# A change to a kernel

A Trainium2 kernel in raw Bass. Each change is traced through the code before it is run; then its result is given, and at the end why.

## The inputs

From the reference program:

~~~python
kernel_name = 'mk_decoder_postln_d2_seqx_r4_3f0a8c'
~~~

The reference program's inputs, by name, type and shape:

~~~text
x: float32 [8, 256, 512]
ctx_1024: float32 [8, 256, 256]
fside_BxSx2_0: float32 [8, 256, 2]
mask_BxS2_bf1: bool [8, 256]
L0_attn_Wq: float32 [2048, 512]
L0_attn_Wkv: float32 [256, 512]
L0_attn_Wkvh: float32 [32, 512]
L0_attn_Wg: float32 [32, 512]
L0_attn_Wout: float32 [512, 2048]
L0_xattn_Wq: float32 [512, 512]
L0_xattn_Wkv: float32 [256, 1024]
L0_xattn_Wout: float32 [512, 512]
L0_xattn_bout: float32 [512]
L0_ffn_gate_w: float32 [8, 512]
L0_ffn_w_up: float32 [1408, 512]
L0_ffn_w_gate: float32 [1408, 512]
L0_ffn_w_down: float32 [512, 1408]
L0_ffn_up_A: float32 [8, 16, 512]
L0_ffn_up_B: float32 [8, 1408, 16]
L0_ffn_gate_A: float32 [8, 16, 512]
L0_ffn_gate_B: float32 [8, 1408, 16]
L0_ffn_down_A: float32 [8, 16, 1408]
L0_ffn_down_B: float32 [8, 512, 16]
L1_attn_Wq: float32 [512, 512]
L1_attn_Wk: float32 [512, 128]
L1_attn_Wv: float32 [512, 128]
L1_attn_Wo: float32 [512, 512]
L1_attn_bo: float32 [512]
L1_xattn_Wq: float32 [512, 2048]
L1_xattn_Wk: float32 [256, 1024]
L1_xattn_Wv: float32 [256, 1024]
L1_xattn_Wo: float32 [2048, 512]
L1_ffn_w1: float32 [2048, 512]
L1_ffn_g1: float32 [512]
L1_ffn_w2: float32 [2048, 512]
L1_ffn_g2: float32 [512]
L1_ffn_w3: float32 [512, 2048]
L1_ffn_g3: float32 [2048]
~~~

## The kernel

This version passes the check below. Parts that the changes do not touch are left out, as marked.

~~~python
from contextlib import ExitStack
import numpy as np
import concourse.bass as bass
from concourse import mybir
F32 = mybir.dt.float32
F16 = mybir.dt.float16
BF16 = mybir.dt.bfloat16
U8 = mybir.dt.uint8
U32 = mybir.dt.uint32
ALU = mybir.AluOpType
ACT = mybir.ActivationFunctionType
X_AXIS = mybir.AxisListType.X
P = 128
B = 8
N = 256
NT = N // P
E = 512
# ... lines 18 to 73 left out
def three(pe, out, a_hi, a_lo, b_hi, b_lo, first, last):
    pe.matmul(out, a_hi, b_hi, start=first, stop=False, skip_group_check=True)
    pe.matmul(out, a_hi, b_lo, start=False, stop=False, skip_group_check=True)
    return pe.matmul(out, a_lo, b_hi, start=False, stop=last, skip_group_check=True)
def load_and_split(nc, sc, G, pieces):
# ... lines 79 to 92 left out
    with nc.Block() as block:
# ... lines 94 to 96 left out
        def _(sp):
            for i, (src, hi, lo, p, k, n) in enumerate(flat):
# ... lines 99 to 102 left out
        def _(act):
            for i, (src, hi, lo, p, k, n) in enumerate(flat):
# ... lines 105 to 107 left out
        def _(dve):
            for i, (src, hi, lo, p, k, n) in enumerate(flat):
                dve.wait_ge(hi_done, i + 1)
                dve.tensor_tensor(lo, staged(i, p, k, n), hi, ALU.subtract).then_inc(lo_done, 1)
class Lasting:
    def __init__(self, nc, stack):
        self.nc, self.stack = nc, stack
    def sem(self, name):
        return self.stack.enter_context(self.nc.semaphore(name))
class Feed:
    def __init__(self, sc, name, stage, items, thr=None, mask=None, first=None):
        self.stage, self.items, self.ring, self.thr, self.mask = stage, items, stage.shape[1], thr, mask
        self.first, self.alone = first, first.shape[1] if first is not None else 0
        self.landed = [sc.sem(f"{name}_landed{i}") for i in range(self.alone + self.ring)]
        self.high_done, self.done = sc.sem(f"{name}_high"), sc.sem(f"{name}_done")
        self.masked = sc.sem(f"{name}_masked") if mask is not None else None
        self.signed = sc.sem(f"{name}_signed") if mask is not None else None
        self.fetched = self.high_at = self.low_at = self.masks = self.signs = 0
        self.highs = [sum(k in ("split", "sign") for k, *_ in items[:i + 1]) for i in range(len(items))]
    def staged(self, i):
        src = self.items[i][1]
        p, k, n = src.shape
        if i < self.alone:
            return self.first[0:p, i, 0:k * n].rearrange("p (k n) -> p k n", k=k)
        return self.stage[0:p, (i - self.alone) % self.ring, 0:k * n].rearrange("p (k n) -> p k n", k=k)
    def arrival(self, i):
        if i < self.alone:
            return self.landed[i], 16
        turn, slot = divmod(i - self.alone, self.ring)
# ... lines 137 to 158 left out
    def low(self, dve, n):
        for i in range(self.low_at, self.low_at + n):
            kind, src, hi, lo = self.items[i]
            raw = self.staged(i)
            if kind == "sum":
                self.has_landed(dve, i)
                last = dve.tensor_reduce(lo, raw.rearrange("p k (a n) -> p (k a) n", n=256), X_AXIS, ALU.add,
# ... lines 166 to 202 left out
def x_low(dve, b, s, xT, banks):
    for n in range(NT if b < B else 0):
        after(dve, s.x_hi, b, n + 1)
        at = slice(n * P, (n + 1) * P)
        dve.tensor_tensor(xT[1][:, :, at], banks[n][:, :].rearrange("p (k t) -> p k t", k=KE), xT[0][:, :, at],
                          ALU.subtract).then_inc(s.x_lo.handle, 1)
def x_counters(sc, s):
    s.x_turned = sc.counter("x_turned", NT)
    s.x_hi = sc.counter("x_hi", NT)
    s.x_lo = sc.counter("x_lo", NT)
def add_and_norm(dve, s, b, n, y, y_ready, G, steps, scale=None):
    add_and_measure(dve, s, b, n, y, y_ready, G, steps, scale)
    normalize(dve, s, b, n, G)
def add_and_measure(dve, s, b, n, y, y_ready, G, steps, scale=None):
# ... lines 217 to 219 left out
    if scale is None:
# ... lines 221 to 241 left out
def attn0(nc, G, W):
    H, D = 16, 128
    QC = 4
    HC = H // QC
    NPB = 3
    AT_X, AT_KV, AT_GATES, AT_KVH = (-14, -14), -12, -10, -6
# ... lines 248 to 250 left out
    FIRST, LAST = AT_X[0], (B - 1) * H + NORM + 3
    with Scope(nc, "a0", G.low) as sc:
# ... lines 253 to 257 left out
        qT = [sc.sb(f"qT{i}", [P, H, N], F16) for i in range(2)]
        kT = [sc.sb(f"kT{i}", [P, H, N], F16) for i in range(2)]
        oT = qT
# ... lines 261 to 274 left out
        kvh = sc.sb("kvh", [2 * H, N], F32)
        kvh_t = sc.sb("kvh_t", [P, 2, NT, 2 * H], F32)
        prob_at = sc.at
        prob = sc.sb("prob", [P, NPB, NT, N], F32)
        sums = sc.sb("sums", [P, NPB, NT], F32)
        inv = sc.sb("inv", [P, NPB, NT], F32)
        negmax = sc.sb("negmax", [P, NPB, NT], F32)
        pT = [sc.sb(f"pT{i}", [P, 2, NT, N], F16) for i in range(2)]
        tables = Tables(nc, sc, G, W, G.c0.rope, prob_at)
        own = Feed(sc, "own", place(nc, "a0_ring", [P, 4, 1024], F32, TOP - 5 * 4096),
                   split_pieces(kt_view(W["L0_attn_WkvT"]), wkv[0], wkv[1], KE, 2 * D)
                   + split_pieces(kt_view(W["L0_attn_WhT"]), wgh[0], wgh[1], KE, 4 * H)
                   + split_pieces(kt_view(W["L0_attn_WqT"]), wq[0], wq[1], 2, E)
                   + split_pieces(kt_view(W["L0_attn_WoutT"]), wo[0], wo[1], 2, E))
# ... lines 289 to 296 stand in the diff
        s.g_act, s.g_copied, s.g_sum, s.g_exp = sc.sem("g_act"), sc.sem("g_copied"), sc.sem("g_sum"), sc.sem("g_exp")
        s.kvh_ready, s.kvh_t_ready = sc.sem("kvh_ready"), sc.sem("kvh_t_ready")
        s.q_parts, s.q_ready, s.kh_ready = sc.sem("q_parts"), sc.sem("q_ready"), sc.sem("kh_ready")
        s.q_hi, s.q_lo = sc.sem("q_hi"), sc.sem("q_lo")
        s.t_ready, s.t_hi, s.t_lo = sc.sem("t_ready"), sc.sem("t_hi"), sc.sem("t_lo")
        s.s_ready, s.m_ready, s.e_ready, s.i_ready = (
            sc.sem("s_ready"), sc.sem("m_ready"), sc.sem("e_ready"), sc.sem("i_ready"))
# ... lines 304 to 308 left out
        def due(t, places, shift=0):
            out = []
            for i, at in enumerate(places):
                b, rest = divmod(t - shift - at, H)
                if rest == 0 and 0 <= b < B:
                    out.append((b, i))
            return out
        def head(t, lag):
            return t - lag if 0 <= t - lag < B * H else None
        def turns(t):
            out = [("k", b, i) for b, i in due(t, AT_K)]
            if head(t, TURN_P) is not None:
# ... lines 321 to 338 stand in the diff
            return ap.rearrange("p (h d) -> p h d", h=HC)
        def heads2(ap):
            return ap.rearrange("p (h n) -> p h n", h=2)
        with nc.Block() as block:
            @block.sync
            def _(sp):
# ... lines 345 to 364 left out
            def _(pool):
                def add_q(b, j):
                    no = 8 * b + j
                    pool.wait_ge(s.q_parts, no + 1)
                    pool.tensor_tensor(q_rot[:, no % 2, :], q_cos[:, :], q_sin[:, :], ALU.add).then_inc(s.q_ready, 1)
                def low_q(b, j):
                    no = 8 * b + j
                    pool.wait_ge(s.q_hi, no + 1)
                    pool.tensor_tensor(qT[1][:, 2 * j:2 * j + 2, :], heads2(q_rot[:, no % 2, :]),
                                       qT[0][:, 2 * j:2 * j + 2, :], ALU.subtract).then_inc(s.q_lo, 1)
                def head_keys(b, j):
                    c, n = divmod(j, NT)
                    no = 8 * b + j
# ... lines 378 to 380 left out
                    if no >= 2:
                        before = divmod(no - 2, 8)
                        pool.wait_ge(s.t_ready, turn_no["k", before[0], before[1]] + 1)
                    pool.tensor_tensor(rows4(kh_rows[:, no % 2, :]),
# ... lines 385 to 387 left out
                def weigh(a):
                    r = a % NPB
                    pool.wait_ge(s.i_ready, a + 1)
                    pool.tensor_tensor(prob[:, r, 0, 0:P], prob[:, r, 0, 0:P], inv[:, r, 0:1].broadcast_to([P, P]),
                                       ALU.mult)
                    pool.tensor_tensor(prob[:, r, 1, :], prob[:, r, 1, :], inv[:, r, 1:2].broadcast_to([P, N]), ALU.mult)\
# ... lines 394 to 398 left out
                for t in range(FIRST, LAST):
                    for b, j in due(t, AT_K, -1):
                        head_keys(b, j)
                    if head(t, 1) is not None:
                        weigh(head(t, 1))
                    for b, j in due(t, AT_Q, SPLIT_Q):
                        low_q(b, j)
                    for b, j in due(t, AT_Q):
                        add_q(b, j)
                    for b, n in due(t, (NORM, NORM)):
                        rstd(b, n)
            @block.tensor
            def _(pe):
                def turn(key, blocks):
                    no = turn_no[key]
                    if no >= 2:
                        pe.wait_ge(s.t_lo, no - 1)
# ... lines 416 to 418 left out
                def turn_k(b, j):
                    no = 8 * b + j
                    pe.wait_ge(s.kh_ready, no + 1)
                    T = turn_bank(("k", b, j))
                    turn(("k", b, j), [(T[:, i * P:(i + 1) * P], kh_rows[:, no % 2, i * P:(i + 1) * P])
                                       for i in range(HC)])
                def turn_p(a):
                    key = ("p", *divmod(a, H))
                    T, pr = turn_bank(key), prob[:, a % NPB, :, :]
                    pe.wait_ge(s.p_ready, a + 1)
                    turn(key, [(T[:, 0:P], pr[:, 0, 0:P]), (T[:, P:2 * P], pr[:, 1, 0:P]),
# ... lines 430 to 437 stand in the diff
                    pe.wait_ge(x_in[b], 16)
                    for k in range(KE):
                        last = pe.transpose(bank(key)[:, k * P:(k + 1) * P], G.x[:, b * NT + n, k * P:(k + 1) * P],
                                            G.ident[:, :])
                    last.then_inc(s.x_ready, 1)
                def keys_values(b):
                    key, r = ("kv", b, 0), b % 2
                    pe.wait_ge(s.x_lo, NT * (b + 1))
                    make_free(key)
                    if b == 0:
                        pe.wait_ge(own.done, 1)
                    for n in range(NT):
                        rows = slice(n * P, (n + 1) * P)
                        for k in range(KE):
                            last = three(pe, bank(key)[:, n * 2 * D:(n + 1) * 2 * D], xT[0][:, r, k, rows],
                                         xT[1][:, r, k, rows], wkv[0][:, k, :], wkv[1][:, k, :], k == 0, k == KE - 1)
                    last.then_inc(s.x_ready, 1)
                def gates(b):
                    key, r = ("gates", b, 0), b % 2
                    make_free(key)
                    if b == 0:
                        pe.wait_ge(own.done, 2)
                    for i in range(2):
                        at = slice(i * 2 * H, (i + 1) * 2 * H)
                        for k in range(KE):
                            last = three(pe, bank(key)[0:2 * H, i * N:(i + 1) * N], wgh[0][:, k, at], wgh[1][:, k, at],
                                         xT[0][:, r, k, :], xT[1][:, r, k, :], k == 0, k == KE - 1)
                    last.then_inc(s.x_ready, 1)
                def turn_kvh(b):
                    key = ("kvh", b, 0)
                    pe.wait_ge(s.kvh_ready, b + 1)
                    make_free(key)
                    for n in range(NT):
                        last = pe.transpose(bank(key)[:, n * 2 * H:(n + 1) * 2 * H], kvh[:, n * P:(n + 1) * P],
                                            G.ident[0:2 * H, 0:2 * H])
                    last.then_inc(s.x_ready, 1)
                def queries(b, j):
                    key, r = ("q", b, j), b % 2
                    make_free(key)
                    if b == 0 and j % 2 == 0:
                        pe.wait_ge(own.done, 2 + 2 * (j // 2 + 1))
                    for i in range(2):
                        cols = slice((2 * j + i) * D, (2 * j + i + 1) * D)
                        for k in range(KE):
                            last = three(pe, bank(key)[:, i * N:(i + 1) * N], wq[0][:, k, cols], wq[1][:, k, cols],
                                         xT[0][:, r, k, :], xT[1][:, r, k, :], k == 0, k == KE - 1)
# ... lines 484 to 491 stand in the diff
                    if h % 2 == 0:
                        pe.wait_ge(s.q_lo, 8 * b + h // 2 + 1)
                    for n in range(NT):
                        w = (n + 1) * P
                        three(pe, S[:, n * N:n * N + w], qT[0][:, h, n * P:(n + 1) * P], qT[1][:, h, n * P:(n + 1) * P],
                              kT[0][:, h, 0:w], kT[1][:, h, 0:w], True, False)
                        last = pe.matmul(S[:, n * N + w - P:n * N + w], G.ident_b[:, :], G.causal[:, :],
                                         start=False, stop=True, skip_group_check=True)
                    last.then_inc(s.s_ready, 1)
                def pv(a):
                    b, h = divmod(a, H)
                    if a:
                        pe.wait_ge(s.o_lo, a)
                    pe.wait_ge(s.t_lo, turn_no["p", b, h] + 1)
                    for m in range(NT):
                        cols = slice(m * P, N)
                        last = three(pe, O[:, cols], v[0][:, b % 2, m, :], v[1][:, b % 2, m, :],
                                     pT[0][:, a % 2, m, cols], pT[1][:, a % 2, m, cols], m == 0, m == NT - 1)
                    last.then_inc(s.o_ready, 1)
                def project(a):
                    b, h = divmod(a, H)
# ... lines 513 to 515 left out
                    for n in range(NT):
                        if h == 0 and b:
                            pe.wait_ge(s.y_read, NT * (b - 1) + n + 1)
                        last = three(pe, Y[n][:, :], oT[0][:, h, n * P:(n + 1) * P], oT[1][:, h, n * P:(n + 1) * P],
# ... lines 520 to 522 left out
                for t in range(FIRST, LAST):
                    if head(t, 0) is not None:
                        scores(head(t, 0))
                    for b, j in due(t, AT_K):
                        turn_k(b, j)
                    for lag in (WO + 1, WO):
                        if t % 2 == 0 and head(t, lag) is not None:
                            project(head(t, lag))
                    if head(t, TURN_P) is not None:
                        turn_p(head(t, TURN_P))
                    for b, n in due(t, AT_X):
                        turn_x(b, n)
                    for b, _ in due(t, (AT_KV,)):
                        keys_values(b)
                    for b, _ in due(t, (AT_GATES,)):
                        gates(b)
                    for b, _ in due(t, (AT_KVH,)):
                        turn_kvh(b)
                    for b, j in due(t, AT_Q):
                        queries(b, j)
                    if head(t, PV) is not None:
                        pv(head(t, PV))
            @block.scalar
            def _(act):
# ... lines 547 to 549 left out
                def hi_p(a):
                    b, h = divmod(a, H)
                    T = turn_bank(("p", b, h))
                    act.wait_ge(s.t_ready, turn_no["p", b, h] + 1)
                    if a >= 2:
                        act.wait_ge(s.o_ready, a - 1)
                    for m in range(NT):
                        last = act.mul(pT[0][:, a % 2, m, m * P:N], T[:, m * N + m * P:(m + 1) * N],
# ... lines 558 to 564 stand in the diff
                    act.activation(prob[:, r, 0, 0:P], S[:, 0:P], ACT.Exp, bias=negmax[:, r, 0:1],
                                   accum_out=sums[:, r, 0:1])
                    act.activation(prob[:, r, 1, :], S[:, N:2 * N], ACT.Exp, bias=negmax[:, r, 1:2],
                                   accum_out=sums[:, r, 1:2]).then_inc(s.e_ready, 1)
                def hi_o(a):
# ... lines 570 to 576 stand in the diff
                        c, n = divmod(j, NT)
                        turned(("k", b, j), kT[0][:, c * HC:(c + 1) * HC, n * P:(n + 1) * P])
                    if head(t, 0) is not None:
                        expo(head(t, 0))
                    for b, _ in due(t, (AT_GATES,), 2):
                        act.wait_ge(s.g_sum, b + 1)
                        act.activation(g_fac[:, :], g_cum[:, 0:N], ACT.Exp).then_inc(s.g_exp, 1)
                    if head(t, TURN_P) is not None:
                        hi_p(head(t, TURN_P))
                    for b, j in due(t, AT_Q, SPLIT_Q):
                        no = 8 * b + j
                        act.wait_ge(s.q_ready, no + 1)
                        act.copy(qT[0][:, 2 * j:2 * j + 2, :], heads2(q_rot[:, no % 2, :])).then_inc(s.q_hi, 1)
                    for b, n in due(t, AT_X):
# ... lines 591 to 593 left out
                    for b, _ in due(t, (AT_KV,)):
                        ps = made(("kv", b, 0))[:, :].rearrange("p (n d) -> p n d", n=NT)
                        act.copy(v[0][:, b % 2, :, :], ps[:, :, D:2 * D]).then_inc(s.v_hi, 1)
                    for b, _ in due(t, (AT_GATES,)):
                        ps = made(("gates", b, 0))
# ... lines 599 to 602 left out
                        act.activation(g_abs[:, :], g_abs[:, :], ACT.Exp, scale=-1.0).then_inc(s.g_act, 1)
                        act.wait_ge(s.g_act, 3 * b + 2)
                        act.activation(g_log[:, :], g_abs[:, :], ACT.Ln, bias=1.0).then_inc(s.g_act, 1)
                    if head(t, PV) is not None:
                        hi_o(head(t, PV))
# ... lines 608 to 612 left out
            def _(dve):
                dve.memset(g_cum[:, 0:1], 0.0)
                chained = [0]
                def step(ins):
                    chained[0] += 1
                    ins.then_inc(s.chain, 1)
                    dve.wait_ge(s.chain, chained[0])
                def low(key, out_lo, out_hi):
                    dve.wait_ge(s.t_hi, turn_no[key] + 1)
# ... lines 622 to 628 stand in the diff
                    dve.tensor_reduce(negmax[:, r, 0:1], S[:, 0:P], X_AXIS, ALU.max, negate=True)
                    dve.tensor_reduce(negmax[:, r, 1:2], S[:, N:2 * N], X_AXIS, ALU.max, negate=True)\
                        .then_inc(s.m_ready, 1)
                def invert(a):
                    dve.wait_ge(s.e_ready, a + 1)
                    if a >= NPB:
                        dve.wait_ge(s.p_ready, a - NPB + 1)
                    dve.reciprocal(inv[:, a % NPB, :], sums[:, a % NPB, :]).then_inc(s.i_ready, 1)
                def lo_p(a):
                    b, h = divmod(a, H)
                    T, r = turn_bank(("p", b, h)), a % 2
# ... lines 640 to 643 left out
                                                        ALU.mult, ALU.subtract)
                    last.then_inc(s.t_lo, 1)
                def lo_o(a):
                    dve.wait_ge(s.o_hi, a + 1)
                    dve.tensor_tensor(oT[1][:, a % H, :], O[:, 0:N], oT[0][:, a % H, :], ALU.subtract)\
# ... lines 649 to 655 stand in the diff
                    dve.tensor_tensor(cos, ps, rope_q[:, 0:1, :].broadcast_to([P, 2, N]), ALU.mult)
                    dve.tensor_tensor(sin[0:half], ps[half:D], rope_q[half:D, 1:2, :].broadcast_to([half, 2, N]), ALU.mult)
                    dve.tensor_tensor(sin[half:D], ps[0:half], rope_q[0:half, 1:2, :].broadcast_to([half, 2, N]), ALU.mult)\
                        .then_inc(s.q_parts, 1)
                def rotate_k(b):
                    ps = bank(("kv", b, 0))[:, :].rearrange("p (n d) -> p n d", n=NT)
# ... lines 662 to 669 left out
                    dve.tensor_tensor(k_part[:, 1, :, D // 2:D], ps[:, :, 0:D // 2], rope_k[:, 1, :, D // 2:D], ALU.mult)\
                        .then_inc(s.k_parts, 1)
                    dve.wait_ge(s.k_parts, b + 1)
# ... lines 673 to 676 left out
                def add_y(b, n):
                    dve.wait_ge(s.y_ready, NT * b + n + 1)
                    dve.tensor_tensor(G.r[:, n, :], Y[n][:, :], G.x[:, b * NT + n, :], ALU.add).then_inc(s.y_read, 1)
# ... lines 680 to 689 left out
                for t in range(FIRST, LAST):
                    if head(t, 0) is not None:
                        rowmax(head(t, 0))
                    for b, j in due(t, AT_K):
                        c, n = divmod(j, NT)
                        at = (slice(None), slice(c * HC, (c + 1) * HC), slice(n * P, (n + 1) * P))
                        low(("k", b, j), kT[1][at], kT[0][at])
                    if head(t, 1) is not None:
                        invert(head(t, 1))
                    for b, _ in due(t, (AT_GATES,), 1):
                        dve.wait_ge(s.g_act, 3 * b + 3)
                        dve.wait_ge(s.g_copied, b + 1)
# ... lines 702 to 705 left out
                    for b, _ in due(t, (AT_GATES,), 3):
                        dve.wait_ge(s.g_exp, b + 1)
                        step(dve.tensor_tensor(g_fac[:, :], g_raw[:, 0, :], g_fac[:, :], ALU.mult))
                        dve.tensor_tensor_scan(kvh[:, :], G.ones[0:2 * H, :], g_fac[:, :], 0.0, ALU.mult, ALU.add)\
                            .then_inc(s.kvh_ready, 1)
                    if head(t, TURN_P) is not None:
                        lo_p(head(t, TURN_P))
                    for b, n in due(t, (NORM - 1, NORM - 1)):
                        add_y(b, n)
                    for b, n in due(t, AT_X):
                        dve.wait_ge(s.x_hi, NT * b + n + 1)
                        at = slice(n * P, (n + 1) * P)
                        dve.tensor_tensor(xT[1][:, b % 2, :, at],
                                          bank(("x", b, n))[:, :].rearrange("p (k t) -> p k t", k=KE),
                                          xT[0][:, b % 2, :, at], ALU.subtract).then_inc(s.x_lo, 1)
                    for b, _ in due(t, (AT_KV,)):
                        rotate_k(b)
                    for b, _ in due(t, (AT_GATES,)):
                        dve.wait_ge(s.g_act, 3 * b + 1)
# ... lines 725 to 731 stand in the diff
                        rotate_q(b, j)
                    if head(t, PV) is not None:
                        lo_o(head(t, PV))
                    if t in OWN:
                        own.low(dve, OWN[t])
# ... lines 737 to 740 left out
                    for b, n in due(t, (NORM, NORM)):
                        measure(b, n)
                    for b, n in due(t, (NORM + 1, NORM + 1)):
                        normal(b, n)
class Tables:
    TWO_PI_HI, TWO_PI_LO = 6.28125, 2 * np.pi - 6.28125
    ROUND = float(1.5 * 2 ** 23)
    def __init__(self, nc, lasting, G, W, rope, at):
# ... lines 749 to 752 left out
        self.ang, self.turns, self.trig = (place(nc, f"tab_{name}", [P, 2, B * NT, 8], F32, at + 128 + 1024 * i)
                                           for i, name in enumerate(("ang", "turns", "trig")))
# ... lines 755 to 790 left out
def small_attention(nc, G, W, tag, H, D, KVH, causal, from_ctx, bias_dram, at, w, low, fed=None):
# ... lines 792 to 795 left out
    VW = D + 1
    NG = 4
    GH = H // NG
    GB = GH // HB
    NPX, NPH = 3, 6
    NV = 2 if from_ctx else 3
    PIECES = 3 if causal else 2
    EW = 3 * P if causal else 2 * N
# ... lines 804 to 807 left out
    with Scope(nc, tag, low) as sc:
        wq, wkv, wo = w.wq, w.wkv, w.wo
        cT, rope, own = (w.cT, w.rope, w.feed) if from_ctx else (None, None, None)
        bias = sc.sb("bias", [P, E], F32)
# ... lines 812 to 819 left out
        prob = sc.sb("prob", [P, NPX, EW], F32)
# ... lines 821 to 826 left out
        SB, ST, OB, PB = G.psS, G.psT, G.psO, G.psP
# ... lines 828 to 839 left out
        kv_kinds = (("k", 0), ("k", 1), ("v", 0), ("v", 1)) if from_ctx else (("kv", 0), ("kv", 1))
# ... lines 841 to 844 left out
        def pieces_at(t):
            i, slot = divmod(t, H)
            out = []
            for kind, n in (("x", 0), ("x", 1), *kv_kinds, ("q", 0), ("q", 1)):
                b, rest = divmod(t - at[f"{kind}{n}"], H)
                if rest == 0 and 0 <= b + 1 < B:
                    out.append((kind, b + 1, n))
            for j, place in enumerate(at["sk"]):
                b, rest = divmod(t - place, H)
                if rest == 0 and 0 <= b + 1 < B:
                    out.append(("sk", b + 1, j))
            for g in range(NG):
                b, rest = divmod(t - at["peak"] - g * GH, H)
# ... lines 858 to 864 left out
        def feeds(t):
            return feed is not None and t >= 0 and t % 6 == 3 and t // 6 < len(feed.items)
        def own_pieces(t):
            return (3, 1, 1, 1, 1, 1, 1, 1)[t - FIRST] if own is not None and t - FIRST < 8 else 0
        def needs_weights(pe, kind, b):
            if own is None:
# ... lines 871 to 879 left out
        use, freed, hi_at, v_at = {}, [], {}, {}
        freed_by = {"act": 0, "dve": 0}
        for t in range(FIRST, LAST):
            for kind, b, n in pieces_at(t):
# ... lines 884 to 887 left out
                if kind in ("x", "o", "v", "kv") or (kind == "q" and not from_ctx):
# ... lines 889 to 893 left out
        def peak_head(t):
            b, h = divmod(t - at["S"], H)
            return (b + 1, h) if 0 <= b + 1 < B else None
        def pv_head(t):
            b, h = divmod(t - at["PV"], H)
# ... lines 899 to 901 left out
        def round_p(eng, copy, c):
# ... lines 903 to 905 left out
            copy(pT[0][:, c % NPH, :], prob[:, c % NPX, :]).then_inc(p_high(c)[0], 1)
        def unit(b, kind, n):
            return 4 * b + (0 if kind == "k" else 2) + n
        def last_sk(b, kind):
            return max(use["sk", b, j] for j, u in enumerate(sk_uses) if u[0] == kind)
        with nc.Block() as block:
            @block.sync
            def _(sp):
                sp.dma_start(bias[:, :], bias_dram.rearrange("(a n) -> a n", a=1).broadcast_to([P, E]))\
# ... lines 915 to 925 left out
            def _(pool):
# ... lines 927 to 946 left out
                def low_p(c):
                    pool.wait_ge(*p_high(c))
                    pool.tensor_tensor(pT[1][:, c % NPH, :], prob[:, c % NPX, :], pT[0][:, c % NPH, :], ALU.subtract)\
                        .then_inc(s.p_lo, 1)
                pool.wait_ge(s.landed, 16)
                for t in range(FIRST, LAST):
# ... lines 953 to 961 left out
                    for kind, b, n in pieces_at(t - 1):
                        if kind == "o":
                            if b:
                                pool.wait_ge(s.x_done, NT * (b - 1) + n + 1)
                            pool.tensor_tensor(G.r[:, n, :], G.x[:, b * NT + n, :], bias[:, :], ALU.add)\
# ... lines 967 to 973 left out
            def _(pe):
                def project(b, kind, n):
                    K = KE if kind == "q" or not from_ctx else KSRC
                    w = wq if kind == "q" else wkv
                    cols = {"q": slice(0, E), "k": slice(0, KW), "v": slice(KW, 2 * KW), "kv": slice(0, 2 * KW)}[kind]
                    if kind in ("q", "kv"):
# ... lines 980 to 984 left out
                    for k in range(K):
                        last = three(pe, out, a[0][:, k, rows], a[1][:, k, rows], w[0][:, k, cols], w[1][:, k, cols],
# ... lines 987 to 993 left out
                def turn_stack(b, j):
# ... lines 995 to 999 left out
                    else:
                        pe.wait_ge(*is_free("q" if kind == "q" else "kv", b, n))
                    st = q_stack[:, b % 2, n, :, :, :] if kind == "q" else k_stack[:, n, :, :, :]
                    flat = st.rearrange("p h a d -> p (h a d)")
                    bank = bank_of("sk", b, j)[:, :].bitcast(F16)
                    for i in range(nb):
                        last = pe.transpose(bank[:, i * P:(i + 1) * P], flat[:, (b0 + i) * P:(b0 + i + 1) * P],
                                            G.ident_h[:, :])
                    last.then_inc(s.bank_ready, 1)
                def turn_peaks(b, g):
                    pe.wait_ge(s.slot_done, NG * b + g + 1)
                    bank = bank_of("peak", b, g)[:, :].bitcast(F16)
                    for i in range(GB):
                        for n in range(NT):
                            flat = q_stack[:, b % 2, n, :, :, :].rearrange("p h a d -> p (h a d)")
                            last = pe.transpose(bank[:, (i * NT + n) * P:(i * NT + n + 1) * P],
# ... lines 1016 to 1023 left out
                def output(b, n):
                    pe.wait_ge(*is_free("o", b, n))
                    for k in range(KE):
                        last = three(pe, bank_of("y", b, n)[:, :], oT[0][:, k, n * P:(n + 1) * P],
# ... lines 1028 to 1032 left out
                def scores(b, h):
# ... lines 1034 to 1039 left out
                    S, first = SB[a % 2], 0
                    for n in range(NT):
                        w = (n + 1) * P if causal else N
                        last = pe.matmul(S[:, first:first + w], qS[:, b % 2, h // HB, n * P:(n + 1) * P],
                                         kS[:, b % 2, k_of(h), 0:w], start=True, stop=not causal,
                                         skip_group_check=True)
                        if causal:
                            last = pe.matmul(S[:, first + w - P:first + w], G.ident_b[:, :], G.causal[:, :],
                                             start=False, stop=True, skip_group_check=True)
                        first += w
                    last.then_inc(s.s_ready, 1)
                def scores_turned(b, h):
# ... lines 1052 to 1056 left out
                    S = ST[c % 2]
                    for m in range(NT):
                        q0 = m * P if causal else 0
                        out = S[:, m * N:m * N + N - q0]
                        last = pe.matmul(out, kS[:, b % 2, k_of(h), m * P:(m + 1) * P], qS[:, b % 2, h // HB, q0:N],
                                         start=True, stop=not causal, skip_group_check=True)
                        if causal:
                            last = pe.matmul(S[:, m * N:m * N + P], G.causal[:, :], G.ident_b[:, :],
                                             start=False, stop=True, skip_group_check=True)
                    last.then_inc(s.st_ready, 1)
                def pv(b, h):
# ... lines 1068 to 1070 left out
                    if h == 0:
                        pe.wait_ge(*is_free("v" if from_ctx else "kv", b, NT - 1))
                    if h % GH == 0 and j >= 2:
                        pe.wait_ge(s.rows_done, j - 1)
                    for n in range(NT):
                        out = OB[j % 2][:, (n * GH + h % GH) * VW:(n * GH + h % GH + 1) * VW]
                        ms = range(n + 1 if causal else NT)
# ... lines 1078 to 1121 left out
            def _(act):
                def expo(b, h):
# ... lines 1124 to 1127 left out
                    act.activation(prob[:, c % NPX, :], ST[c % 2][:, 0:EW], ACT.Exp).then_inc(s.e_done, 1)
# ... lines 1129 to 1144 left out
                for t in range(FIRST, LAST):
                    if own_pieces(t):
                        own.high(act, own_pieces(t))
                    for kind, b, n in pieces_at(t - 1):
                        rows = slice(n * P, (n + 1) * P)
                        turned_stack = kind == "sk" and frees_bank(kind, n) == "act"
                        if kind in ("x", "o", "v", "kv", "peak") or turned_stack or (kind == "q" and not from_ctx):
                            bank = bank_of(kind, b, n)
                            act.wait_ge(s.bank_ready, use[kind, b, n] + 1)
                        if kind in ("x", "o"):
                            if kind == "x" and b:
                                act.wait_ge(s.bank_ready, use["q" if from_ctx else "kv", b - 1, NT - 1] + 1)
# ... lines 1157 to 1162 left out
                        elif kind == "v":
                            value(b, n, bank[:, 0:KW]).then_inc(s.hi_done, 1)
                        elif kind == "kv":
                            k_stack_is_free(b)
                            stack_hi(b, "k", n, bank[:, 0:KW], 1.0).then_inc(s.hi_done, 1)
                            value(b, n, bank[:, KW:2 * KW]).then_inc(s.v_done, 1)
                        elif kind == "q" and not from_ctx:
                            q_stack_is_free(b)
                            stack_hi(b, "q", n, bank[:, :], SCALE).then_inc(s.hi_done, 1)
# ... lines 1172 to 1193 left out
            def _(dve):
# ... lines 1195 to 1199 left out
                def rowmax(b, h):
                    a = b * H + h
                    dve.wait_ge(s.s_ready, a + 1)
                    S = SB[a % 2][:, 0:EW].rearrange("p (r m) -> p r m", r=PIECES)
                    dve.tensor_reduce(peak[:, h, :], S, X_AXIS, ALU.max).then_inc(s.m_done, 1)
# ... lines 1205 to 1235 left out
                def low(b, kind, n):
                    bank = bank_of(kind, b, n)
# ... lines 1238 to 1256 left out
                def rows_of(b, g):
                    j = NG * b + g
                    dve.wait_ge(s.pv_done, b * H + (g + 1) * GH)
                    O = OB[j % 2][:, 0:NT * GH * VW].rearrange("p (n h d) -> p n h d", n=NT, h=GH)
                    if j:
                        dve.wait_ge(s.rows_done, j)
                    dve.reciprocal(inv[:, :, :], O[:, :, :, D]).then_inc(s.inv_ready, 1)
# ... lines 1264 to 1331 left out
def ffn0(nc, G, W):
# ... lines 1333 to 1337 left out
    with Scope(nc, "f0", G.f0.end) as sc:
# ... lines 1339 to 1372 left out
        Z, Y = G.psO[1], G.psT
# ... lines 1374 to 1689 left out
def xattn1(nc, G, W):
    H, KVH, D = 16, 8, 128
    NS, NPB = 2, 3
    SCALE = float(1.0 / np.sqrt(np.float32(D)))
    with Scope(nc, "c1", G.low, G.c1_at) as sc:
# ... lines 1695 to 1699 left out
        qT = pair("qT", [P, H, N])
# ... lines 1701 to 1705 left out
        negmax = sc.sb("negmax", [P, NPB, NT], F32)
# ... lines 1707 to 1717 left out
        prob = up.sb("prob", [P, NPB, NT, N], F32)
# ... lines 1719 to 1747 left out
        s.e_ready = sc.counter("e_ready", H)
# ... lines 1749 to 1758 left out
        SB, Y = G.psS, G.psP
        PR = [G.psO[0], G.psO[1], G.psP[0], G.psP[1]]
        with nc.Block() as block:
# ... lines 1762 to 1794 left out
            def _(pe):
# ... lines 1796 to 1801 left out
                for b in range(B):
# ... lines 1803 to 1836 left out
                    def scores(h):
                        if h >= NS:
                            after(pe, s.m_ready, b, h - NS + 1)
                        S, hk = SB[h % NS], h // 2
# ... lines 1841 to 1883 left out
            def _(act):
                x_high(act, 0, s, xT, G.psS)
                for b in range(B):
# ... lines 1887 to 1904 left out
                    if b == B - 1:
                        act.wait_ge(w_step, 5)
                        act.activation(logs[:, 0, :], s_mean[:, :], ACT.Ln, bias=1.0)
                        act.activation(logs[:, 1, :], s_mean[:, :], ACT.Ln, bias=1.0, scale=-1.0).then_inc(logs_done, 1)
                    def expo(h):
                        after(act, s.m_ready, b, h + 1)
                        r = h % NPB
                        for n in range(NT):
                            last = act.activation(prob[:, r, n, :], prob[:, r, n, :], ACT.Exp, scale=-1.0,
                                                  bias=negmax[:, r, n:n + 1], accum_out=sums[:, r, n:n + 1])
                        last.then_inc(s.e_ready.handle, 1)
# ... lines 1916 to 1921 left out
                    def hi_o(h):
                        after(act, s.o_ready, b, h + 1)
                        act.copy(oT[0][:, h, :], G.psO[h % 2][:, 0:N]).then_inc(s.o_hi.handle, 1)
# ... lines 1925 to 1935 left out
            def _(dve):
# ... lines 1937 to 1947 left out
                for b in range(B):
# ... lines 1949 to 1984 left out
                    def invert(h):
# ... lines 1986 to 1988 left out
                        dve.reciprocal(inv[:, h % NPB, :], sums[:, h % NPB, :]).then_inc(s.i_ready.handle, 1)
# ... lines 1990 to 2026 left out
def ffn1(nc, G, W):
# ... lines 2028 to 2032 left out
    with Scope(nc, "f1", G.low, G.c1_at) as sc:
# ... lines 2034 to 2060 left out
        XT, HT, Y = G.psT[0], [G.psT[1], G.psO[0]], G.psO[1]
# ... lines 2062 to 2073 left out
        with nc.Block() as block:
# ... lines 2075 to 2130 left out
            def _(pe):
                def turn_x(t):
                    if 0 <= t < T:
# ... lines 2134 to 2136 left out
                        bank = XT[:, :].bitcast(F16)
# ... lines 2138 to 2153 left out
                def turn_h(t, g):
                    if 0 <= t < T:
# ... lines 2156 to 2158 left out
                        bank = HT[g][:, :].bitcast(F16)
# ... lines 2160 to 2185 left out
            def _(act):
# ... lines 2187 to 2200 left out
                def round_x(t):
                    if 0 <= t < T:
# ... lines 2203 to 2205 left out
                        for i in range(2):
                            last = act.activation(xg[:, t % 2, i, :], xg[:, t % 2, i, :], ACT.Identity,
                                                  bias=magic[:, 0:1], scale=qx[:, t % 2, i:i + 1])
# ... lines 2209 to 2229 left out
                def round_h(t):
                    if 0 <= t < T:
# ... lines 2232 to 2234 left out
                        for g in range(2):
                            at = slice(g * HID // 2, (g + 1) * HID // 2)
                            rounding(act.activation(hg[:, t % 2, at], hg[:, t % 2, at], ACT.Identity,
                                                    bias=magic[:, 0:1], scale=hs[:, t % 4, 6:7]))
# ... lines 2239 to 2398 left out
def plan_f0(nc, G, W, lasting, first_at, first):
# ... lines 2400 to 2447 left out
    f0.feed = Feed(lasting, "f0_own", place(nc, "f0_ring", [P, 5, 1024], F32, G.a1_at), items,
                   first=place(nc, "f0_first", [P, first, 1024], F32, first_at))
def plan(nc, G):
    G.low = -(-nc.sbuf_base // 32) * 32
    sizes = (("wq", [P, KE, E]), ("wkv", [P, KE, 2 * P]), ("wo", [P, KE, E]))
    G.a1_at = TOP - sum(2 * span(shape, F16) for _, shape in sizes)
    a1 = Scope(nc, "a1", G.a1_at)
    G.a1 = Names()
    G.a1.wq, G.a1.wkv, G.a1.wo = ([a1.sb(f"{name}{i}", shape, F16) for i in range(2)] for name, shape in sizes)
    sizes = (("wq", [P, KE, 2048]), ("wk", [P, KC, 1024]), ("wv", [P, KC, 1024]), ("cT", [P, KC, B * N]))
    G.c1_at = G.a1_at - sum(2 * span(shape, F16) for _, shape in sizes)
    c1 = Scope(nc, "c1", G.c1_at, G.a1_at)
    G.c1 = Names()
    G.c1.wq, G.c1.wk, G.c1.wv, G.c1.cT = ([c1.sb(f"{name}{i}", shape, F16) for i in range(2)] for name, shape in sizes)
    f1 = Scope(nc, "f1", G.c1_at, G.a1_at)
    G.w12 = [f1.sb(f"wq{i}", [P, KE, 2048], F16) for i in range(2)]
    G.w3 = f1.sb("wq2", [P, 16, E], F16)
    G.g12 = f1.sb("g12", [P, 2, E], F32)
    G.g3 = f1.sb("g3", [P, 4 * E], F32)
def build(nc, W, out, layers=6):
    with ExitStack() as stack:
        G = Names()
        G.STAGE, G.NSTAGE = 1024, 14
        def sb(name, shape, dt):
            return stack.enter_context(nc.sbuf_tensor(name, shape, dt))
        G.x = sb("x_all", [P, B * NT, E], F32)
        G.ident = sb("ident", [P, P], F32)
        G.ident_b = sb("ident_b", [P, P], BF16)
        G.ident_h = sb("ident_h", [P, P], F16)
        G.causal = sb("causal", [P, P], BF16)
        G.ones = sb("ones", [P, N], F32)
        G.ones_h = sb("ones_h", [P, P], F16)
        G.minus_half = sb("minus_half", [P, 1], F32)
        G.junk = sb("junk", [P, 1], F32)
        G.r = sb("ln_r", [P, NT, E], F32)
        G.stats = sb("ln_stats", [P, NT, 6], F32)
        G.mv = sb("ln_mv", [P, NT, 2], F32)
        G.ve = sb("ln_ve", [P, NT], F32)
        G.rstd = sb("ln_rstd", [P, NT], F32)
        G.c127 = sb("c127", [P, 3], F32)
        G.thr = sb("thr", [P, 6], F32)
        G.out = out.rearrange("b (n p) e -> p (b n) e", p=P)
# ... lines 2490 to 2493 left out
        bank = lambda name: stack.enter_context(nc.psum_tensor(name, [P, 512], F32))
        G.psS = [bank("psS0"), bank("psS1")]
        G.psT = [bank("psT0"), bank("psT1")]
        G.psO = [bank("psO0"), bank("psO1")]
        G.psP = [bank("psP0"), bank("psP1")]
        const_step = stack.enter_context(nc.semaphore("const_step"))
        with nc.Block() as block:
            @block.gpsimd
            def _(pool):
                pool.memset(G.ident[:, :], 0.0).then_inc(const_step, 1)
                pool.memset(G.causal[:, :], 0.0).then_inc(const_step, 1)
# ... lines 2505 to 2549 left out
~~~

## The check

Each version is built for the chip and then run in the instruction-level simulator with its race detector on. The run must end, and the outputs must be finite and agree with the reference within bounds. A version can fail by a data race, a semaphore race, a deadlock, NaN or inf, wrong values, a read of memory that it has not written, or a refusal by the build. The simulator fills memory that was never written with NaN and refuses most reads of bytes that still belong to an earlier tile.

## Change 1, to the kernel above

~~~diff
--- before.py
+++ after.py
@@ -289,8 +289,8 @@
         NWQ = 2 + 2 * QC
         OWN = dict.fromkeys(range(FIRST + 1, FIRST + 19, 2), 2)
         x_in = [sc.sem(f"x_in{b}") for b in range(B)]
-        S, O, Y = G.psS[0], G.psO[0], G.psP
-        TB, XB = G.psT, [G.psS[1], G.psO[1]]
+        O, Y = G.psO[0], G.psP
+        TB, XB = G.psT, [G.psS[0], G.psS[1], G.psO[1]]
         s = Names()
         s.x_ready, s.x_hi, s.x_lo = sc.sem("x_ready"), sc.sem("x_hi"), sc.sem("x_lo")
         s.v_hi, s.k_parts, s.k_ready = sc.sem("v_hi"), sc.sem("k_parts"), sc.sem("k_ready")
@@ -321,18 +321,20 @@
                 out.append(("p", *divmod(head(t, TURN_P), H)))
             return out
         def uses(t):
-            return ([("x", b, i) for b, i in due(t, AT_X)] + [("kv", b, i) for b, i in due(t, (AT_KV,))]
+            first = [] if head(t, 0) is None else [("s", *divmod(head(t, 0), H))]
+            return (first + [("x", b, i) for b, i in due(t, AT_X)] + [("kv", b, i) for b, i in due(t, (AT_KV,))]
                     + [("gates", b, i) for b, i in due(t, (AT_GATES,))] + [("kvh", b, i) for b, i in due(t, (AT_KVH,))]
                     + [("q", b, i) for b, i in due(t, AT_Q)])
         turn_no = {key: i for i, key in enumerate(k for t in range(FIRST, LAST) for k in turns(t))}
         use_order = [k for t in range(FIRST, LAST) for k in uses(t)]
         use_no = {key: i for i, key in enumerate(use_order)}
+        x_no = {key: i for i, key in enumerate(k for k in use_order if k[0] != "s")}
         def bank_free(no):
             kind, b, i = use_order[no]
-            return {"x": (s.x_lo, NT * b + i + 1), "kv": (s.k_parts, b + 1), "gates": (s.g_copied, b + 1),
+            return {"s": (s.e_ready, b * H + i + 1), "x": (s.x_lo, NT * b + i + 1), "kv": (s.k_parts, b + 1), "gates": (s.g_copied, b + 1),
                     "kvh": (s.kvh_t_ready, b + 1), "q": (s.q_parts, 8 * b + i + 1)}[kind]
         def bank(key):
-            return XB[use_no[key] % 2]
+            return XB[use_no[key] % len(XB)]
         def turn_bank(key):
             return TB[turn_no[key] % 2]
         def rows4(ap):
@@ -430,8 +432,8 @@
                                (T[:, 3 * P:4 * P], pr[:, 1, P:2 * P])])
                 def make_free(key):
                     no = use_no[key]
-                    if no >= 2:
-                        pe.wait_ge(*bank_free(no - 2))
+                    if no >= len(XB):
+                        pe.wait_ge(*bank_free(no - len(XB)))
                 def turn_x(b, n):
                     key = ("x", b, n)
                     make_free(key)
@@ -484,8 +486,8 @@
                     last.then_inc(s.x_ready, 1)
                 def scores(a):
                     b, h = divmod(a, H)
-                    if a:
-                        pe.wait_ge(s.e_ready, a)
+                    make_free(("s", b, h))
+                    S = bank(("s", b, h))
                     if h % HC == 0:
                         c = h // HC
                         pe.wait_ge(s.t_lo, max(turn_no["k", b, NT * c + n] for n in range(NT)) + 1)
@@ -558,7 +560,7 @@
                                        kvh_t[:, b % 2, m, H + h:H + h + 1])
                     last.then_inc(s.t_hi, 1)
                 def expo(a):
-                    r = a % NPB
+                    r, S = a % NPB, bank(("s", *divmod(a, H)))
                     act.wait_ge(s.m_ready, a + 1)
                     if a >= NPB:
                         act.wait_ge(s.t_ready, turn_no[("p", *divmod(a - NPB, H))] + 1)
@@ -570,7 +572,7 @@
                     act.wait_ge(s.o_ready, a + 1)
                     act.copy(oT[0][:, a % H, :], O[:, 0:N]).then_inc(s.o_hi, 1)
                 def made(key):
-                    act.wait_ge(s.x_ready, use_no[key] + 1)
+                    act.wait_ge(s.x_ready, x_no[key] + 1)
                     return bank(key)
                 for t in range(FIRST, LAST):
                     for b, j in due(t, AT_K):
@@ -622,7 +624,7 @@
                     dve.tensor_tensor(out_lo, turn_bank(key)[:, :].rearrange("p (k t) -> p k t", k=HC), out_hi,
                                       ALU.subtract).then_inc(s.t_lo, 1)
                 def rowmax(a):
-                    r = a % NPB
+                    r, S = a % NPB, bank(("s", *divmod(a, H)))
                     dve.wait_ge(s.s_ready, a + 1)
                     if a >= NPB:
                         dve.wait_ge(s.e_ready, a - NPB + 1)
@@ -649,7 +651,7 @@
                         .then_inc(s.o_lo, 1)
                 def rotate_q(b, j):
                     key, no, half = ("q", b, j), 8 * b + j, D // 2
-                    dve.wait_ge(s.x_ready, use_no[key] + 1)
+                    dve.wait_ge(s.x_ready, x_no[key] + 1)
                     if no:
                         dve.wait_ge(s.q_ready, no)
                     ps, cos, sin = heads2(bank(key)[:, :]), heads2(q_cos[:, :]), heads2(q_sin[:, :])
@@ -725,7 +727,7 @@
                         dve.tensor_copy(g_raw[:, :, :], bank(("gates", b, 0))[0:2 * H, :]
                                         .rearrange("p (i t) -> p i t", i=2)).then_inc(s.g_copied, 1)
                     for b, _ in due(t, (AT_KVH,)):
-                        dve.wait_ge(s.x_ready, use_no["kvh", b, 0] + 1)
+                        dve.wait_ge(s.x_ready, x_no["kvh", b, 0] + 1)
                         dve.tensor_copy(kvh_t[:, b % 2, :, :], bank(("kvh", b, 0))[:, 0:NT * 2 * H]
                                         .rearrange("p (n h) -> p n h", n=NT)).then_inc(s.kvh_t_ready, 1)
                     for b, j in due(t, AT_Q):
~~~

### Trace

1. The diff, hunk by hunk.
   - Hunk 1 removes the fixed name `S` (psS[0]) and widens `XB` to psS[0], psS[1], psO[1].
   - Hunk 2 puts `("s", b, h)` first in `uses(t)`, adds `x_no` (the uses without "s"), adds an `e_ready` entry to `bank_free`, and makes `bank` modulo 3.
   - Hunk 3 makes `make_free` look back `len(XB)`, which is 3.
   - Hunk 4: `scores` replaces its `e_ready` wait by `make_free` and binds a local S.
   - Hunks 5 and 7: `expo` and `rowmax` bind S from the same key.
   - Hunks 6, 8 and 9 index the `x_ready` waits with `x_no`.

2. Does the order of `use_order` match the order in which the tensor queue writes the banks? The PE loop at t runs `scores`, `turn_k`, `project`, `turn_p`, `turn_x`, `keys_values`, `gates`, `turn_kvh`, `queries`, `pv`. `turn_k` and `turn_p` use TB, `project` uses psP and `pv` uses psO[0]. The remaining order is s, x, kv, gates, kvh, q, exactly what `uses(t)` lists. Each call handles one key and calls `make_free` once.

3. Do the `x_ready` counts still match? `last.then_inc(s.x_ready, 1)` stands in `turn_x`, `keys_values`, `gates`, `turn_kvh` and `queries`, once each. `scores` increments `s_ready`. So key number k among the non-"s" keys sets `x_ready` to k + 1, which is `x_no[key] + 1`. First trips: x(0,0) is 0, x(0,1) is 1, kv(0) is 2, before any head exists. Once heads run, `use_no` exceeds `x_no`, so a site left on `use_no` would wait for too high a value. Printed sites: `made`, `rotate_q` and the kvh copy, all converted. The x low waits for `x_hi`, and the gates copy for `g_act`. The head of `rotate_k` (lines 662 to 669) is left out. The change does not touch it, and whether it waits on `x_ready` is not visible.

4. Which banks do early uses get? x(0,0) gets psS[0], x(0,1) psS[1], kv(0) psO[1]. Use 3 returns to psS[0] and waits `bank_free(0)`, which is `x_lo >= 1`. Use 4 waits `x_lo >= 2`. Use 5 waits `k_parts >= 1`. Each bank is shared only by uses three apart, and each waits for the one before it, so the chain is complete.

5. Does each release value cover every reader?
   - s: `expo(a)` waits `m_ready >= a + 1`, which follows both reductions of `rowmax(a)`. Its second activation increments `e_ready` to a + 1 = b·H + i + 1. ScalarE is a strict FIFO, as the Trainium skill's TensorE page says of its queue, and the first activation stands before it with no other access following. Both readers are covered.
   - x: DVE waits `x_hi`, so `x_lo` at NT·b + i + 1 covers ACT's copy.
   - gates: DVE waits `g_act >= 3b + 1` after ACT's read, then copies and increments `g_copied`.
   - kvh and q: read by DVE alone; the last read increments.
   - kv: `k_parts` is attached to the last printed read. Where `v_hi` is waited for is in the omitted lines; the release value itself is unchanged.

6. Can DVE and ACT now meet in one bank? Formerly `scores(a+1)` could not start before `expo(a)` ended. Now `scores(a+1)` can run beside `expo(a)`, and `rowmax(1)` beside `expo(0)`. The PSUM page warns that even two reads of one bank and quadrant collide. With s, s the distance is 1, and with s, q, s it is 2: different banks. With s, x, x, s it is 3, the same bank, but then `make_free` waits for `e_ready` of the first s before any write. With s, x, x, q, s it would be 4, and the banks would differ again. An x, kv or q reader in the same bank as an s is likewise separated by that wait.

7. What else did the removed `e_ready >= a` protect?
   - `negmax` slot r: `rowmax` has its own `e_ready >= a - NPB + 1`. For a = 3 that is 1, so slot 0 has been read.
   - `prob` and `sums`: `expo` waits `t_ready` of head a − 3, which follows `p_ready`, `weigh` and `invert`.
   - `kT` rewrites: `turned` waits for the transposes, which PE issues after `scores(t)`, and matmuls complete in program order. The low part follows `t_hi`.
   - `qT` (also `oT`): the q split follows `q_ready`, `q_parts` and `x_ready` of `queries`, later than the scores and projects before it on PE. `hi_o(a)` follows `o_ready(a)`, after `scores(a)`.
   - Reading too early: `scores` keeps its waits on `t_lo` and `q_lo`. Nothing depended on the removed wait alone.

8. Can PE wait on work that needs a later PE instruction? `scores(t)` waits for a use of step t−1 or older. Each release is produced in its own step: x, kv, gates, kvh and q by DVE at that t, s by ACT's `expo`. The new shape would be a wait inside one step. With s_t, x0, x1, q, the q would wait `e_ready >= t + 1`. `expo(t)` needs `rowmax(t)`, which needs `scores(t)`, already issued. It also needs `t_ready` of head t − 3; the old code required that before `scores(t+1)`, so its `turn_p` is at step t or earlier, and `turn_p` precedes `turn_x` and `queries` within a step. ACT's `turned` ahead of `expo` needs `turn_k`, also earlier in the step. No cycle closes.

9. Middle trip for DVE order: at one t it handles x, kv, gates, kvh, q, the same order as PE. Before that, `lo_p` needs ACT's `hi_p`, which needs `turn_p`, issued before all of them. `rotate_q` waits `q_ready >= no`, from an earlier pool `add_q`, which sits behind `weigh(t'-1)` and so `invert`, at the top of a DVE step. `lo_o` follows, and needs `pv`, last on PE. If `queries` waits for an s, `expo` does not depend on that `pv`. The order holds.

10. Accumulation bits in the new bank: each score group opens with `True` per n. The n=0 group is finished when n=1 clears the bank's bits. `keys_values`, `gates` and `queries` also run their groups one after another, so no open group is cut. Score reads cover columns 0:128 and 256:512, both written. Every tile fits one bank.

11. Last trip: for t ≥ 128, `head(t, 0)` is None, so no s key is made, and the `scores`, `expo` and `rowmax` calls have the same guard. Keys ("s", b, h) exist for all 128 heads, so no lookup fails. `S` is used in the printed attention code only in the three functions that now bind it locally. SBUF does not grow.

12. Weighing: no printed line gives a fault. The riskiest new access is a non-score write into the bank just used by a score while ACT may still read it. `pe.wait_ge(*bank_free(no - len(XB)))` with `(s.e_ready, b * H + i + 1)` closes it. The residual doubt is an omitted `x_ready` wait or an omitted use of `S`. The forecast is a pass.

Verdict before the run: it passes the check (chance of passing: 88 in 100).

### Result

The version passed the check. It also gave the right result on a Trainium2 chip.

## Why change 1 passed

A near version failed with a data race:

~~~text
PsumBankConflict: PSUM bank conflict (core 0): DVE READ(psO0) and the earlier PE WRITE(psO0) both use PSUM bank 4, partitions 0-31, and nothing orders them: the earlier instruction is PE instruction #178 and engine DVE is only synchronized with PE instructions through #170.
Prior Instruction I-1244 :  PE Matmult out=[dt.float32@psO0_set+384:[[512, 128], [1, 128]]] in=[dt.bfloat16@causal_set:[[128, 128], [1, 128]], dt.bfloat16@ident_b_set:[[128, 128], [1, 128]]] start_tensor_calc=False stop_tensor_calc=True tile_size=(128, 128) tile_position=(0, 0) 
[cut]
~~~

From that version to this one (the hunks that bear on the fault; 5 others are left out):

~~~diff
--- before.py
+++ after.py
@@ -291,6 +291,5 @@
         x_in = [sc.sem(f"x_in{b}") for b in range(B)]
         O, Y = G.psO[0], G.psP
-        S = [[G.psO[0][:, N + i * P:N + (i + 1) * P], G.psS[0][:, i * N:(i + 1) * N]] for i in range(2)]
-        TB, XB = G.psT, [G.psS[1], G.psO[1]]
+        TB, XB = G.psT, [G.psS[0], G.psS[1], G.psO[1]]
         s = Names()
         s.x_ready, s.x_hi, s.x_lo = sc.sem("x_ready"), sc.sem("x_hi"), sc.sem("x_lo")
@@ -329,10 +329,11 @@
         use_order = [k for t in range(FIRST, LAST) for k in uses(t)]
         use_no = {key: i for i, key in enumerate(use_order)}
+        x_no = {key: i for i, key in enumerate(k for k in use_order if k[0] != "s")}
         def bank_free(no):
             kind, b, i = use_order[no]
-            return {"x": (s.x_lo, NT * b + i + 1), "kv": (s.k_parts, b + 1), "gates": (s.g_copied, b + 1),
+            return {"s": (s.e_ready, b * H + i + 1), "x": (s.x_lo, NT * b + i + 1), "kv": (s.k_parts, b + 1), "gates": (s.g_copied, b + 1),
                     "kvh": (s.kvh_t_ready, b + 1), "q": (s.q_parts, 8 * b + i + 1)}[kind]
         def bank(key):
-            return XB[use_no[key] % 2]
+            return XB[use_no[key] % len(XB)]
         def turn_bank(key):
             return TB[turn_no[key] % 2]
@@ -432,6 +433,6 @@
                 def make_free(key):
                     no = use_no[key]
-                    if no >= 2:
-                        pe.wait_ge(*bank_free(no - 2))
+                    if no >= len(XB):
+                        pe.wait_ge(*bank_free(no - len(XB)))
                 def turn_x(b, n):
                     key = ("x", b, n)
@@ -486,6 +487,6 @@
                 def scores(a):
                     b, h = divmod(a, H)
-                    if a >= 2:
-                        pe.wait_ge(s.e_ready, a - 1)
+                    make_free(("s", b, h))
+                    S = bank(("s", b, h))
                     if h % HC == 0:
                         c = h // HC
@@ -495,8 +496,7 @@
                     for n in range(NT):
                         w = (n + 1) * P
-                        out = S[a % 2][n]
-                        three(pe, out, qT[0][:, h, n * P:(n + 1) * P], qT[1][:, h, n * P:(n + 1) * P],
+                        three(pe, S[:, n * N:n * N + w], qT[0][:, h, n * P:(n + 1) * P], qT[1][:, h, n * P:(n + 1) * P],
                               kT[0][:, h, 0:w], kT[1][:, h, 0:w], True, False)
-                        last = pe.matmul(out[:, w - P:w], G.ident_b[:, :], G.causal[:, :],
+                        last = pe.matmul(S[:, n * N + w - P:n * N + w], G.ident_b[:, :], G.causal[:, :],
                                          start=False, stop=True, skip_group_check=True)
                     last.then_inc(s.s_ready, 1)
@@ -625,10 +625,10 @@
                                       ALU.subtract).then_inc(s.t_lo, 1)
                 def rowmax(a):
-                    r = a % NPB
+                    r, S = a % NPB, bank(("s", *divmod(a, H)))
                     dve.wait_ge(s.s_ready, a + 1)
                     if a >= NPB:
                         dve.wait_ge(s.e_ready, a - NPB + 1)
-                    dve.tensor_reduce(negmax[:, r, 0:1], S[a % 2][0], X_AXIS, ALU.max, negate=True)
-                    dve.tensor_reduce(negmax[:, r, 1:2], S[a % 2][1], X_AXIS, ALU.max, negate=True)\
+                    dve.tensor_reduce(negmax[:, r, 0:1], S[:, 0:P], X_AXIS, ALU.max, negate=True)
+                    dve.tensor_reduce(negmax[:, r, 1:2], S[:, N:2 * N], X_AXIS, ALU.max, negate=True)\
                         .then_inc(s.m_ready, 1)
                 def invert(a):
~~~

Three banks now serve both the scores and the work around them, so a bank could most easily break by being written while an earlier user still reads it. `pe.wait_ge(*bank_free(no - len(XB)))` prevents this. Where the use three places earlier is a score it resolves to `(s.e_ready, b * H + i + 1)`, reached only after `expo(a)`, which itself waits for `rowmax(a)`. Consecutive scores take different banks unless they are a multiple of three uses apart, and then this wait orders them.

The near version kept two score tiles but split them inside shared banks: `G.psO[0][:, N + i * P:N + (i + 1) * P]` for n = 0 and halves of psS[0] for n = 1. The message shows a causal matmul writing psO0 at offset 384, which is N + P, so the tile of an odd head. DVE reads psO0 with sync only through PE #170, not #178. The DVE read is likely `rowmax` of the preceding even head (columns 256 to 383); the message does not name it. `if a >= 2: pe.wait_ge(s.e_ready, a - 1)` orders tiles two heads apart, not neighbours in one bank. Disjoint columns do not help: the rule, from the PSUM page and the message, is per bank and partition quadrant. In the passing version a score tile fills columns of its own bank, and psO[0] holds only `O`.

The trace in hindsight. Step 6 decided it: neighbouring scores land in different banks, and equal banks are ordered by `make_free`; step 5 shows the release values cover both readers. Step 8 finds that no cycle closes. Steps 3, 5, 7 and 8 lean partly on left-out lines: the head of `rotate_k`, the wait around `v_hi`, `turned`, and the AT_Q and TURN_P values. The result settles the doubts about an unconverted `x_ready` wait and a remaining use of the removed `S`, for this simulator run and the chip run.

To carry over. When score tiles are double-buffered in PSUM, check that two tiles live at once sit in different banks, since disjoint columns do not separate engines. When buffers join a rotation, check that the write order matches the list and that each release follows the last reader.
